# A change to a kernel

A Trainium2 kernel in Tile for eight cores. Each change is traced through the code before it is run; then its result is given, and at the end why.

## The inputs

From the reference program:

~~~python
kernel_name = 'mk_flamingo_gated_d1_seqx_r8_33b8e8'
~~~

The reference program's inputs, by name, type and shape, before any split over the cores:

~~~text
x: bfloat16 [32, 128, 128]
ctx_1024: bfloat16 [32, 128, 128]
g_xattn: bfloat16 [1]
g_ffn: bfloat16 [1]
L0_xattn_w_out: bfloat16 [128, 128]
L0_xattn_b_out: bfloat16 [128]
L0_ffn_Wg: bfloat16 [128, 8]
L0_ffn_W1: bfloat16 [8, 128, 512]
L0_ffn_b1: bfloat16 [8, 512]
L0_ffn_W2: bfloat16 [8, 512, 128]
L0_ffn_b2: bfloat16 [8, 128]
~~~

## The kernel

This version passes the check below. Parts that the changes do not touch are left out, as marked.

~~~python
import math
import concourse.bass as bass
from concourse import mybir
F32 = mybir.dt.float32
BF16 = mybir.dt.bfloat16
U32 = mybir.dt.uint32
I32 = mybir.dt.int32
ALU = mybir.AluOpType
ACT = mybir.ActivationFunctionType
AX = mybir.AxisListType
ALL = ("core_a", "core_b", "hbm")
def input_shard_spec():
    return {"x": (ALL, None, None), "ctx_1024": (ALL, None, None)}
def kernel(tc, ins, outs):
    nc = tc.nc
    x, ctx = ins["x"], ins["ctx_1024"]
    gx, gf = ins["g_xattn"], ins["g_ffn"]
    wo, bo = ins["L0_xattn_w_out"], ins["L0_xattn_b_out"]
    wg = ins["L0_ffn_Wg"]
    w1, b1 = ins["L0_ffn_W1"], ins["L0_ffn_b1"]
    w2, b2 = ins["L0_ffn_W2"], ins["L0_ffn_b2"]
    out = outs[0]
    SC = 1.0 / math.sqrt(128.0)
# ... lines 24 to 30 left out
    ):
        x_sb = cp.tile([128, 4, 128], BF16, name="x_sb")
        c_sb = cp.tile([128, 4, 128], BF16, name="c_sb")
# ... lines 34 to 36 left out
        w1_sb = cp.tile([128, 8, 512], BF16, name="w1_sb")
        w1_bc = cp.tile([128, 8, 512], BF16, name="w1_bc")
        w1f = cp.tile([128, 8, 512], BF16, name="w1f")
        w2_sb = cp.tile([128, 8, 4, 128], BF16, name="w2_sb")
        gs = cp.tile([128, 2], BF16, name="gs")
        wo_sb = cp.tile([128, 128], BF16, name="wo_sb")
        bo_sb = cp.tile([128, 128], BF16, name="bo_sb")
        wg_sb = cp.tile([128, 8], BF16, name="wg_sb")
        wg_bc = cp.tile([128, 8], BF16, name="wg_bc")
        b2_sb = cp.tile([8, 128], BF16, name="b2_sb")
        def load_w1(h):
            es = slice(4 * h, 4 * h + 4)
            nc.sync.dma_start(out=w1_sb[:, es, :], in_=w1[es].rearrange("e d f -> d e f"))
            nc.sync.dma_start(out=w1_bc[:, es, :], in_=w1[es, 127:128, :].rearrange("e d f -> d e f").broadcast_to([128, 4, 512]))
        nc.sync.dma_start(out=gs[:, 0:1], in_=gx[None, :].broadcast_to([128, 1]))
        nc.sync.dma_start(out=gs[:, 1:2], in_=gf[None, :].broadcast_to([128, 1]))
        nc.sync.dma_start(out=bo_sb[:], in_=bo[None, :].broadcast_to([128, 128]))
        nc.sync.dma_start(out=wo_sb[:], in_=wo[:, :])
        load_w1(0)
        nc.sync.dma_start(out=wg_sb[:], in_=wg[:, :])
        nc.sync.dma_start(out=wg_bc[:], in_=wg[127:128, :].broadcast_to([128, 8]))
        nc.sync.dma_start(out=w1f[127:128, :, :], in_=b1[None, :, :])
        load_w1(1)
        nc.sync.dma_start(out=b2_sb[:], in_=b2[:, :])
        for h in range(2):
            es = slice(4 * h, 4 * h + 4)
            nc.sync.dma_start(out=w2_sb[:, es], in_=w2[es].rearrange("e (p c) d -> p e c d", c=4))
        idx = cp.tile([128, 4], I32, name="idx")
        mm = cp.tile([128, 4], I32, name="mm")
        epst = cp.tile([128, 1], F32, name="epst")
        ident = cp.tile([128, 128], BF16, name="ident")
        mhalf = cp.tile([128, 1], F32, name="mhalf")
        dum = cp.tile([128, 128], BF16, name="dum")
        vaug = [cp.tile([128, 16, 9], BF16, name=f"va_{b}") for b in range(4)]
        xn2s = [cp.tile([128, 128], BF16, name=f"xn2_{b}") for b in range(4)]
        def constants():
            nc.vector.memset(dum[:], 0.0)
            nc.vector.memset(epst[:], 1e-5)
            nc.vector.memset(mhalf[:], -0.5)
            nc.vector.memset(onesm[:], 1.0)
            nc.vector.memset(mine[:], 0.0)
            nc.gpsimd.memset(ident[:], 0.0)
            nc.gpsimd.affine_select(out=ident[:], in_=ident[:], compare_op=ALU.not_equal, fill=1.0, base=0,
                                    pattern=[[-1, 128]], channel_multiplier=1)
            nc.gpsimd.iota(idx[:], pattern=[[0, 4]], base=0, channel_multiplier=1)
            nc.gpsimd.iota(mm[:], pattern=[[8, 4]], base=0, channel_multiplier=0)
            nc.vector.tensor_scalar(out=t1[:], in0=idx[:], scalar1=24, scalar2=None, op0=ALU.bitwise_and)
            nc.vector.tensor_tensor(out=msk[:], in0=t1[:], in1=mm[:], op=ALU.is_equal)
            for b in range(4):
                nc.gpsimd.memset(vaug[b][:, :, 8:9], 1.0)
            for b in range(4):
                nc.gpsimd.memset(xn2s[b][:, 127:128], 1.0)
            for b in range(4):
                nc.gpsimd.tensor_copy(out=vaug[b][:, :, 0:8], in_=c_sb[:, b].rearrange("p (h r) -> p h r", r=8))
        msk = cp.tile([128, 4], F32, name="msk")
        t1 = cp.tile([128, 4], I32, name="t1")
        th = cp.tile([128, 2], F32, name="th")
        wot = cp.tile([128, 128], BF16, name="wot")
        bot = cp.tile([128, 128], F32, name="bot")
        xb = cp.tile([128, 4, 128], F32, name="xb")
        wgf = cp.tile([128, 8], BF16, name="wgf")
        km0d = cp.tile([128, 2, 128], BF16, name="km0d")
        km0a = cp.tile([128, 2, 128], BF16, name="km0a")
        km1 = [cp.tile([128, 3, 128], BF16, name=f"km1_{m}") for m in range(4)]
        qt = {}
        xn = [cp.tile([128, 128], BF16, name=f"xn_{b}") for b in range(4)]
        mv = [cp.tile([128, 1, 2], F32, name="mv_0"), cp.tile([128, 3, 2], F32, name="mv_1")]
        rs = [cp.tile([128, 1], F32, name="rs_0"), cp.tile([128, 3], F32, name="rs_1")]
        onesm = cp.tile([128, 128], BF16, name="onesm")
        wide = cp.tile([128, 1], BF16, name="wide")
        mine = cp.tile([128, 16], F32, name="mine")
        every = cp.tile([128, 8, 16], F32, name="every")
        x_all = cp.tile([128, 8, 512], BF16, name="x_all")
        c_all = cp.tile([128, 8, 512], BF16, name="c_all")
        bad = cp.tile([128, 1], I32, name="bad")
        U = [dict() for _ in range(4)]
        def tp_tile(shape, dt, name):
            return ptp.tile(shape, dt, name=name, tag="tp")
        def y_tile():
            return py.tile([128, 128], F32, name="y_ps", tag="y")
        st = [cp.tile([128, 6], F32, name=f"st_{b}") for b in range(4)]
        def ln1_bn(b):
            nc.vector.bn_stats(out=st[b][:], in_=x_sb[:, b])
        def ln1_ag(b):
            nc.vector.bn_aggr(out=mv[min(b, 1)][:, max(b - 1, 0)], in_=st[b][:])
        def ln1_rstd(i):
            nc.scalar.activation(out=rs[i][:], in_=mv[i][:, :, 1], func=ACT.Ln, bias=epst[:])
            nc.scalar.activation(out=rs[i][:], in_=rs[i][:], func=ACT.Exp, scale=-0.5)
        def kprep_t(bs, pool, tag):
            kt_ps = pool.tile([128, 4, 128], BF16, name="kt_ps", tag=tag)
            for b in bs:
                nc.tensor.transpose(kt_ps[:, b], c_sb[:, b], ident[:])
            return kt_ps
        def kmask0(eng, kt_ps):
            if eng is nc.scalar:
                for m in range(2, 4):
                    nc.scalar.activation(out=km0a[:, m - 2], in_=kt_ps[:, 0], func=ACT.Copy, scale=msk[:, m:m + 1])
            else:
                nc.vector.tensor_tensor(out=km0d[:], in0=kt_ps[:, 0].unsqueeze(1).broadcast_to([128, 2, 128]),
                                        in1=msk[:, 0:2].unsqueeze(2).broadcast_to([128, 2, 128]), op=ALU.mult)
        def kmask1(kt_ps, m, eng):
            if eng is nc.scalar:
                nc.scalar.activation(out=km1[m][:], in_=kt_ps[:, 1:4], func=ACT.Copy, scale=msk[:, m:m + 1])
            else:
                nc.vector.tensor_scalar(out=km1[m][:], in0=kt_ps[:, 1:4], scalar1=msk[:, m:m + 1], scalar2=None, op0=ALU.mult)
        def lnq(b):
            i, j = min(b, 1), max(b - 1, 0)
            nc.vector.tensor_scalar(out=xn[b][:], in0=x_sb[:, b], scalar1=mv[i][:, j, 0:1], scalar2=rs[i][:, j:j + 1],
                                    op0=ALU.subtract, op1=ALU.mult)
        def qprep(bs, stage):
            if stage == 0:
                qt_ps = tp_tile([128, 4, 128], BF16, "qt_ps")
                for b in bs:
                    nc.tensor.transpose(qt_ps[:, b], xn[b][:], ident[:])
                qt["ps"] = qt_ps
                return
            qq = cp.tile([128, len(bs), 128], BF16, name=f"qt_{bs[0]}")
            nc.vector.tensor_copy(out=qq[:], in_=qt["ps"][:, bs[0]:bs[-1] + 1])
            for i, b in enumerate(bs):
                qt[b] = qq[:, i]
        def fold(eng, e, half=None):
            fs = slice(0, 512) if half is None else slice(256 * half, 256 * half + 256)
            eng.tensor_tensor(out=w1f[0:127, e, fs], in0=w1_sb[0:127, e, fs], in1=w1_bc[0:127, e, fs], op=ALU.subtract)
        D = {}
        def warm(n):
            for _ in range(n):
                nc.tensor.matmul(D["ps"][:, 0:128], lhsT=dum[:], rhs=dum[:], start=True, stop=True)
        def score_mm(j):
            b, gh = j // 2, j % 2
            u = U[b]
            s_ps = pbig.tile([128, 2, 4, 128], F32, name="s_ps", tag="big")
            for m in range(4):
                for g2 in range(2):
                    rows = slice(64 * gh + 32 * g2, 64 * gh + 32 * g2 + 32)
                    nc.tensor.matmul(s_ps[:, g2, m], lhsT=(km0d, km0a)[m // 2][rows, m % 2] if b == 0 else km1[m][rows, b - 1], rhs=qt[b][rows],
                                     start=True, stop=True, tile_position=(rows.start, 0))
            u["s", gh] = s_ps
        def exp(j):
            b, gh = j // 2, j % 2
            u = U[b]
            u["pt", gh] = wp.tile([128, 8, 128], BF16, name=f"pt{gh}")
            nc.scalar.activation(out=u["pt", gh][:].rearrange("p h q -> p (h q)"),
                                 in_=u["s", gh][:].rearrange("p g m q -> p (g m q)"), func=ACT.Exp, scale=SC)
        def av(j):
            b, gh = j // 2, j % 2
            u = U[b]
            if gh == 0:
                u["o_ps"] = py.tile([128, 16, 9], F32, name="o_ps", tag="y")
            for h in range(8):
                nc.tensor.matmul(u["o_ps"][:, 8 * gh + h], lhsT=u["pt", gh][:, h], rhs=vaug[b][:, 8 * gh + h],
                                 start=True, stop=True)
        def norm_r(b):
            u = U[b]
            u["rec"] = wp.tile([128, 16], F32, name="rec")
            nc.vector.reciprocal(out=u["rec"][:], in_=u["o_ps"][:, :, 8])
        def norm_m(b):
            u = U[b]
            u["o"] = wp.tile([128, 16, 8], BF16, name="o_sb")
            nc.vector.tensor_tensor(out=u["o"][:], in0=u["o_ps"][:, :, 0:8],
                                    in1=u["rec"][:].unsqueeze(2).broadcast_to([128, 16, 8]), op=ALU.mult)
        def norm(b):
            norm_r(b)
            norm_m(b)
        def proj_a(b):
            u = U[b]
            ot_ps = tp_tile([128, 128], BF16, "ot_ps")
            nc.tensor.transpose(ot_ps[:], u["o"][:].rearrange("p h r -> p (h r)"), ident[:])
            u["ot"] = wp.tile([128, 128], BF16, name="ot")
            nc.vector.tensor_copy(out=u["ot"][:], in_=ot_ps[:])
        def proj_x(b):
            u = U[b]
            p_ps = tp_tile([128, 128], F32, "p_ps")
            nc.tensor.matmul(p_ps[:], lhsT=u["ot"][:], rhs=wot[:], start=True, stop=True)
            u["x2"] = cp.tile([128, 128], F32, name=f"x2_{b}")
            nc.vector.tensor_tensor(out=u["x2"][:], in0=p_ps[:], in1=xb[:, b], op=ALU.add)
        def proj_n(b):
            u = U[b]
            u["st2"] = wp.tile([128, 6], F32, name="st2")
            nc.vector.bn_stats(out=u["st2"][:], in_=u["x2"][:])
        def proj_g(b):
            u = U[b]
            u["mv2"] = wp.tile([128, 2], F32, name="mv2")
            u["rs2"] = wp.tile([128, 1], F32, name="rs2")
            ve2 = wp.tile([128, 1], F32, name="ve2")
            nc.vector.bn_aggr(out=u["mv2"][:], in_=u["st2"][:])
            nc.gpsimd.tensor_tensor(out=ve2[:], in0=u["mv2"][:, 1:2], in1=epst[:], op=ALU.add)
            nc.gpsimd.tensor_tensor(out=u["rs2"][:], in0=ve2[:], in1=mhalf[:], op=ALU.pow)
        def proj_b(b):
            proj_x(b)
            proj_n(b)
            proj_g(b)
        def xnorm(b):
            u = U[b]
            nc.vector.tensor_scalar(out=xn2s[b][:, 0:127], in0=u["x2"][:, 0:127], scalar1=u["mv2"][:, 0:1],
                                    scalar2=u["rs2"][:], op0=ALU.subtract, op1=ALU.mult)
        def xtr(b):
            u = U[b]
            xt_ps = tp_tile([128, 128], BF16, "xt_ps")
            nc.tensor.transpose(xt_ps[:], xn2s[b][:], ident[:])
            u["xt"] = cp.tile([128, 128], BF16, name=f"xt_{b}")
            nc.vector.tensor_copy(out=u["xt"][:], in_=xt_ps[:])
        def route_a(b):
            u = U[b]
            l_ps = tp_tile([128, 8], F32, "l_ps")
            nc.tensor.matmul(l_ps[:], lhsT=u["xt"][:], rhs=wgf[:], start=True, stop=True)
            u["l"] = cp.tile([128, 8], F32, name=f"l_{b}")
            nc.vector.tensor_copy(out=u["l"][:], in_=l_ps[:])
        def route_m(b):
            u = U[b]
            u["mx"] = cp.tile([128, 8], F32, name=f"mx_{b}")
            nc.vector.max(out=u["mx"][:], in_=u["l"][:])
        def route_k(b):
            u = U[b]
            mask = cp.tile([128, 8], F32, name=f"mask_{b}")
            nc.vector.tensor_scalar(out=mask[:], in0=u["l"][:], scalar1=u["mx"][:, 1:2], scalar2=None, op0=ALU.is_ge)
            u["cnt"] = cp.tile([128, 8], BF16 if b == 3 else F32, name=f"cnt_{b}")
            if b > 0:
                nc.gpsimd.tensor_tensor(out=u["cnt"][:], in0=U[b - 1]["cnt"][:], in1=mask[:], op=ALU.add)
            else:
                u["cnt"] = mask
        def range_check():
            cmax = cp.tile([128, 1], F32, name="cmax")
            nc.vector.tensor_reduce(out=cmax[:], in_=c_sb[:].rearrange("p b d -> p (b d)"), axis=AX.X, op=ALU.max,
                                    apply_absolute_value=True)
            nc.vector.tensor_scalar(out=wide[:], in0=cmax[:], scalar1=16.0, scalar2=None, op0=ALU.is_gt)
        def count_exchange():
            ct_ps = tp_tile([128, 16], F32, "ct_ps")
            nc.tensor.matmul(ct_ps[:, 0:8], lhsT=onesm[:], rhs=U[3]["cnt"][:], start=True, stop=True)
            nc.tensor.matmul(ct_ps[:, 8:9], lhsT=onesm[:], rhs=wide[:], start=True, stop=True)
            nc.vector.tensor_copy(out=mine[:, 0:9], in_=ct_ps[:, 0:9])
            with tc.collective(replica_groups=[list(range(8))], shared_outs=[every[:]], sems=1) as cc:
                (recv,) = cc.sems
                cc.remote_dma_broadcast_einops(every[:], mine[:], remote_sem=recv, repeat="R p f -> S p R f")
                cc.wait_inc(recv, 16, acquire=[every[:]])
        def gather_inputs():
            with tc.collective(replica_groups=[list(range(8))], shared_outs=[x_all[:], c_all[:]], sems=1) as cc:
                (recv,) = cc.sems
                cc.remote_dma_broadcast_einops(x_all[:], x_sb[:].rearrange("p b d -> p (b d)"), remote_sem=recv,
                                               repeat="R p f -> S p R f")
                cc.remote_dma_broadcast_einops(c_all[:], c_sb[:].rearrange("p b d -> p (b d)"), remote_sem=recv,
                                               repeat="R p f -> S p R f")
                cc.wait_inc(recv, 32, acquire=[x_all[:], c_all[:]])
        def verdict():
            tot = cp.tile([128, 9], F32, name="tot9")
            nc.vector.tensor_reduce(out=tot[:], in_=every[:, :, 0:9].rearrange("p r e -> p e r"), axis=AX.X, op=ALU.add)
            top = cp.tile([128, 3], F32, name="top3")
            nc.vector.tensor_reduce(out=top[:, 0:1], in_=tot[:, 0:8], axis=AX.X, op=ALU.max)
            nc.vector.tensor_reduce(out=top[:, 1:2], in_=tot[:, 0:8], axis=AX.X, op=ALU.add)
            nc.vector.tensor_scalar(out=top[:, 1:2], in0=top[:, 1:2], scalar1=0.25, scalar2=None, op0=ALU.mult)
            nc.vector.tensor_scalar(out=top[:, 2:3], in0=tot[:, 8:9], scalar1=4096.0, scalar2=None, op0=ALU.mult)
            worst = cp.tile([128, 1], F32, name="worst")
            nc.vector.tensor_reduce(out=worst[:], in_=top[:], axis=AX.X, op=ALU.max)
            nc.vector.tensor_scalar(out=bad[:], in0=worst[:], scalar1=2048.1, scalar2=None, op0=ALU.is_gt)
        def route_n(b):
            u = U[b]
            u["nb"] = cp.tile([128, 1], F32, name=f"nb_{b}")
            nc.vector.tensor_scalar(out=u["nb"][:], in0=u["mx"][:, 0:1], scalar1=-0.5, scalar2=None, op0=ALU.mult)
        def route_t(b):
            u = U[b]
            u["tt"] = wp.tile([128, 8], F32, name="tt")
            nc.scalar.activation(out=u["tt"][:], in_=u["l"][:], func=ACT.Tanh, scale=0.5, bias=u["nb"][:])
        def r1(b):
            u = U[b]
            u["td"] = wp.tile([128, 8], F32, name="td")
            nc.vector.tensor_scalar(out=u["td"][:], in0=u["tt"][:], scalar1=-1.0, scalar2=1.0, op0=ALU.mult, op1=ALU.add)
        def r2(b):
            u = U[b]
            u["rd"] = wp.tile([128, 8], F32, name="rd")
            nc.vector.reciprocal(out=u["rd"][:], in_=u["td"][:])
        def r3(b):
            u = U[b]
            u["ex"] = wp.tile([128, 8], F32, name="ex")
            u["zz"] = wp.tile([128, 1], F32, name="zz")
            nc.vector.scalar_tensor_tensor(out=u["ex"][:], in0=u["tt"][:], scalar=1.0, in1=u["rd"][:], op0=ALU.add,
                                           op1=ALU.mult, accum_out=u["zz"][:])
        def r4(b):
            u = U[b]
            u["sel"] = wp.tile([128, 8], F32, name="sel")
            u["ps"] = wp.tile([128, 1], F32, name="ps")
            nc.vector.scalar_tensor_tensor(out=u["sel"][:], in0=u["l"][:], scalar=u["mx"][:, 1:2], in1=u["ex"][:],
                                           op0=ALU.is_ge, op1=ALU.mult, accum_out=u["ps"][:])
        def r5(b):
            u = U[b]
            u["den"] = wp.tile([128, 1], F32, name="den")
            nc.vector.scalar_tensor_tensor(out=u["den"][:], in0=u["zz"][:], scalar=1e-9, in1=u["ps"][:], op0=ALU.mult,
                                           op1=ALU.add)
        def r6(b):
            u = U[b]
            u["rden"] = wp.tile([128, 1], F32, name="rden")
            nc.vector.reciprocal(out=u["rden"][:], in_=u["den"][:])
        def r7(b):
            u = U[b]
            u["gg"] = cp.tile([128, 8], F32, name=f"gg_{b}")
            nc.vector.tensor_scalar(out=u["gg"][:], in0=u["sel"][:], scalar1=u["rden"][:], scalar2=th[:, 1:2],
                                    op0=ALU.mult, op1=ALU.mult)
            u["gg16"] = cp.tile([128, 8], BF16, name=f"gg16_{b}")
            nc.gpsimd.tensor_copy(out=u["gg16"][:], in_=u["gg"][:])
        def bias_a(b):
            u = U[b]
            gt_ps = tp_tile([8, 128], BF16, "gt_ps")
            nc.tensor.transpose(gt_ps[:], u["gg16"][:], ident[:])
            u["gt"] = wp.tile([8, 128], BF16, name="gt")
            nc.vector.tensor_copy(out=u["gt"][:], in_=gt_ps[:])
        def bias_b(b):
            u = U[b]
            bb_ps = tp_tile([128, 128], F32, "bb_ps")
            nc.tensor.matmul(bb_ps[:], lhsT=u["gt"][:], rhs=b2_sb[:], start=True, stop=True)
            nc.vector.tensor_tensor(out=u["acc"][:], in0=bb_ps[:], in1=u["acc"][:], op=ALU.add)
        oview = out.rearrange("b s d -> (b s) d").rearrange("(r u p) d -> p r u d", r=8, u=4)
        fin01 = cp.tile([128, 2, 128], BF16, name="fin01")
        fin2 = cp.tile([128, 1, 128], BF16, name="fin2")
        fin3 = cp.tile([128, 1, 128], BF16, name="fin3")
        fins = [fin01[:, 0], fin01[:, 1], fin2[:, 0], fin3[:, 0]]
        H = {}
        def mm1(k, warm=0):
            b, ep = k // 4, k % 4
            u = U[b]
            h_ps = pbig.tile([128, 2, 4, 128], F32, name="h_ps", tag="big")
            for _ in range(warm):
                nc.tensor.matmul(h_ps[:, 0, 0], lhsT=ident[:], rhs=ident[:], start=True, stop=True)
            for e2 in range(2):
                for c in range(4):
                    nc.tensor.matmul(h_ps[:, e2, c], lhsT=w1f[:, 2 * ep + e2].rearrange("p (f c) -> p c f", c=4)[:, c],
                                     rhs=u["xt"][:], start=True, stop=True)
            H[k] = h_ps
        def gelu(k):
            hs = wp.tile([128, 2, 4, 128], BF16, name="hs")
            nc.scalar.activation(out=hs[:].rearrange("p e c q -> p (e c q)"),
                                 in_=H[k][:].rearrange("p e c q -> p (e c q)"), func=ACT.Gelu)
            H[k] = hs
        def mm2(k, mid=()):
            b, ep = k // 4, k % 4
            u = U[b]
            hs = H[k]
            if ep == 0:
                u["acc"] = cp.tile([128, 128], F32, name=f"acc_{b}")
            y_ps = py.tile([128, 2, 128], F32, name="y_ps", tag="y")
            for e2 in range(2):
                e = 2 * ep + e2
                for c in range(4):
                    nc.tensor.matmul(y_ps[:, e2], lhsT=hs[:, e2, c], rhs=w2_sb[:, e, c], start=(c == 0), stop=(c == 3))
            for e2 in range(2):
                e = 2 * ep + e2
                nc.vector.scalar_tensor_tensor(out=fins[b] if e == 7 else u["acc"][:], in0=y_ps[:, e2],
                                               scalar=u["gg"][:, e:e + 1],
                                               in1=u["x2"][:] if e == 0 else u["acc"][:], op0=ALU.mult, op1=ALU.add)
                if e2 == 0:
                    for f in mid:
                        f()
        def exchange(fin, us):
            n = len(us)
            every = cp.tile([128, 8, n, 128], BF16, name=f"every_{us[0]}")
            with tc.collective(replica_groups=[list(range(8))], shared_outs=[every[:]], sems=1) as cc:
                (recv,) = cc.sems
                cc.remote_dma_broadcast_einops(every[:].rearrange("p r u d -> p r (u d)"), fin[:].rearrange("p u d -> p (u d)"),
                                               remote_sem=recv, repeat="R p f -> S p R f")
                cc.wait_inc(recv, 16, acquire=[every[:]])
            for i, uu in enumerate(us):
                nc.sync.dma_start(out=oview[:, :, uu], in_=every[:, :, i])
        EN = mybir.EngineType
        with tc.manual_schedule(engines={EN.PE, EN.Activation, EN.DVE, EN.Pool}):
            constants()
# ... lines 399 to 413 left out
            ln1_rstd(1)
            nc.scalar.activation(out=th[:], in_=gs[:], func=ACT.Exp, scale=2.0)
            kmask1(ka1, 2, nc.scalar)
            qprep([0], 0)
# ... lines 418 to 426 left out
            kmask1(kd1, 0, nc.vector)
            nc.vector.tensor_scalar(out=th[:], in0=th[:], scalar1=1.0, scalar2=None, op0=ALU.add)
            qprep([1, 2, 3], 1)
            nc.vector.reciprocal(out=th[:], in_=th[:])
            kmask1(kd1, 1, nc.vector)
            nc.vector.tensor_scalar(out=th[:], in0=th[:], scalar1=-2.0, scalar2=1.0, op0=ALU.mult, op1=ALU.add)
            kmask1(kd1, 3, nc.vector)
            nc.vector.tensor_scalar(out=bot[:], in0=bo_sb[:], scalar1=th[:, 0:1], scalar2=None, op0=ALU.mult)
            for b in range(4):
                nc.gpsimd.tensor_tensor(out=xb[:, b], in0=bot[:], in1=x_sb[:, b], op=ALU.add)
            fold(nc.gpsimd, 0, 0)
            fold(nc.gpsimd, 0, 1)
# ... lines 439 to 449 left out
            fold(nc.vector, 3)
            nc.gpsimd.tensor_tensor(out=wgf[:], in0=wg_sb[:], in1=wg_bc[:], op=ALU.subtract)
            fold(nc.gpsimd, 2, 0)
            fold(nc.gpsimd, 2, 1)
            exp(3)
            av(2)
            score_mm(4)
            proj_a(0)
            range_check()
            exp(4)
# ... lines 460 to 463 left out
            for e, h in ((4, 0), (4, 1)):
                fold(nc.gpsimd, e, h)
            exp(5)
            av(4)
            score_mm(6)
            proj_a(1)
            fold(nc.vector, 5)
            xnorm(0)
            exp(6)
            av(5)
            score_mm(7)
            xtr(0)
            proj_b(1)
            norm(2)
            for e, h in ((6, 0), (6, 1)):
                fold(nc.gpsimd, e, h)
            exp(7)
            nc.scalar.preload_act_table_set("gelu_and_others")
            av(6)
            route_a(0)
            mm1(0)
            route_m(0)
            route_n(0)
            xnorm(1)
            route_k(0)
            for e, h in ((7, 0), (7, 1)):
                fold(nc.gpsimd, e, h)
            route_t(0)
            av(7)
            mm1(1)
            D["ps"] = y_tile()
            warm(2)
            proj_a(2)
            xtr(1)
            warm(3)
            proj_x(2)
            warm(4)
            r1(0)
            norm_r(3)
            r2(0)
            norm_m(3)
            r3(0)
            proj_n(2)
            r4(0)
            proj_g(2)
            r5(0)
            r6(0)
            r7(0)
            def L(*fs):
                return [lambda f=f, b=b: f(b) for f, b in fs]
            MID = {
                1: L((proj_x, 3)),
                3: L((r4, 1)),
                5: L((xtr, 3)),
                7: L((r4, 2)),
            }
            POST = {
                0: L((route_a, 1), (proj_a, 3), (route_m, 1), (route_n, 1), (route_k, 1)),
                1: L((bias_a, 0), (xnorm, 2), (proj_n, 3)),
                2: L((r1, 1), (bias_b, 0), (r2, 1), (xtr, 2), (proj_g, 3), (r3, 1)),
                3: L((r5, 1), (r6, 1), (route_a, 2), (r7, 1), (route_m, 2), (xnorm, 3), (route_n, 2), (route_k, 2)),
                5: L((bias_a, 1)),
                6: L((r1, 2), (bias_b, 1), (r2, 2), (route_a, 3), (r3, 2), (route_m, 3), (route_n, 3), (route_k, 3)),
                7: L((r5, 2), (r6, 2), (r7, 2)),
                9: L((r1, 3), (bias_a, 2), (r2, 3)),
                10: L((r3, 3), (bias_b, 2), (r4, 3), (r5, 3)),
                11: L((r6, 3), (r7, 3)),
                13: L((bias_a, 3)),
                14: L((bias_b, 3)),
            }
            TANH = {2: 1, 6: 2, 9: 3}
            for k in range(16):
# ... lines 536 to 540 left out
                mm2(k, MID.get(k, ()))
                for f in POST.get(k, ()):
                    f()
                if k == 1:
                    gather_inputs()
                if k == 10:
                    count_exchange()
                if k == 13:
                    verdict()
                if k == 7:
                    exchange(fin01, [0, 1])
                elif k == 11:
                    exchange(fin2, [2])
                elif k == 15:
                    exchange(fin3, [3])
        def slow_path():
            xv = x_all[:].rearrange("p r (b d) -> p (r b) d", b=4)
            cv = c_all[:].rearrange("p r (b d) -> p (r b) d", b=4)
            x2a = cp.tile([128, 32, 128], F32, name="x2a")
            xta = cp.tile([128, 32, 128], BF16, name="xta")
            hota = cp.tile([128, 32, 16], F32, name="hota")
            gwa = cp.tile([128, 32, 4], F32, name="gwa")
            run = cp.tile([128, 16], F32, name="run")
            tri = cp.tile([128, 128], BF16, name="tri")
            io8 = cp.tile([128, 8], U32, name="io8")
            nc.gpsimd.iota(io8[:], pattern=[[1, 8]], base=0, channel_multiplier=0)
            nc.vector.memset(run[:], 0.0)
            nc.gpsimd.memset(tri[:], 1.0)
            nc.gpsimd.affine_select(out=tri[:], in_=tri[:], compare_op=ALU.is_gt, fill=0.0, base=0,
                                    pattern=[[1, 128]], channel_multiplier=-1)
            V = nc.vector
            def T(shape, dt, name):
                return sp.tile(shape, dt, name=name)
            def rstd(src, name):
                sst, smv = T([128, 6], F32, name + "st"), T([128, 2], F32, name + "mv")
                srs = T([128, 1], F32, name + "rs")
                V.bn_stats(out=sst[:], in_=src)
                V.bn_aggr(out=smv[:], in_=sst[:])
                V.tensor_scalar(out=srs[:], in0=smv[:, 1:2], scalar1=1e-5, scalar2=None, op0=ALU.add)
                nc.gpsimd.tensor_tensor(out=srs[:], in0=srs[:], in1=mhalf[:], op=ALU.pow)
                return smv, srs
            def flip(src, name):
                ps = tp_tile([128, 128], BF16, "flip_ps")
                nc.tensor.transpose(ps[:], src, ident[:])
                r = T([128, 128], BF16, name)
                V.tensor_copy(out=r[:], in_=ps[:])
                return r
            with tc.For_i(0, 32, 1) as i:
                xi, ci = T([128, 1, 128], BF16, "xi"), T([128, 1, 128], BF16, "ci")
                V.tensor_copy(out=xi[:], in_=xv[:, bass.ds(i, 1), :])
                V.tensor_copy(out=ci[:], in_=cv[:, bass.ds(i, 1), :])
# ... lines 592 to 596 left out
                for m in range(4):
                    V.tensor_scalar(out=skm[:, m], in0=sk[:], scalar1=msk[:, m:m + 1], scalar2=None, op0=ALU.mult)
                pe = T([128, 16, 128], BF16, "pe")
                dn = T([128, 16], F32, "dn")
                for gh in range(2):
                    s_ps = pbig.tile([128, 2, 4, 128], F32, name="ss_ps", tag="big")
                    for g2 in range(2):
                        rows = slice(64 * gh + 32 * g2, 64 * gh + 32 * g2 + 32)
                        nc.tensor.matmul(s_ps[:, g2].rearrange("p m k -> p (m k)"), lhsT=sq[rows],
                                         rhs=skm[rows].rearrange("p m k -> p (m k)"), start=True, stop=True,
                                         tile_position=(rows.start, 0))
                    nm = T([128, 8], F32, "nm")
                    V.tensor_reduce(out=nm[:], in_=s_ps[:].rearrange("p g m k -> p (g m) k"), axis=AX.X, op=ALU.max)
                    V.tensor_scalar(out=nm[:], in0=nm[:], scalar1=-SC, scalar2=None, op0=ALU.mult)
                    for h in range(8):
                        nc.scalar.activation(out=pe[:, 8 * gh + h], in_=s_ps[:, h // 4, h % 4], func=ACT.Exp, scale=SC,
                                             bias=nm[:, h:h + 1], accum_out=dn[:, 8 * gh + h:8 * gh + h + 1])
                so_ps = py.tile([128, 16, 8], F32, name="so_ps", tag="y")
                for h4 in range(4):
                    pt_ps = tp_tile([128, 4, 128], BF16, "pt_ps")
                    for h in range(4):
                        nc.tensor.transpose(pt_ps[:, h], pe[:, 4 * h4 + h], ident[:])
                    pt = T([128, 4, 128], BF16, "spt")
                    V.tensor_copy(out=pt[:], in_=pt_ps[:])
                    for h in range(4):
                        hh = 4 * h4 + h
                        nc.tensor.matmul(so_ps[:, hh], lhsT=pt[:, h], rhs=ci[:, 0, 8 * hh:8 * hh + 8], start=True, stop=True)
                V.reciprocal(out=dn[:], in_=dn[:])
                so = T([128, 16, 8], BF16, "so")
                V.tensor_tensor(out=so[:], in0=so_ps[:], in1=dn[:].unsqueeze(2).broadcast_to([128, 16, 8]), op=ALU.mult)
                sot = flip(so[:].rearrange("p h r -> p (h r)"), "sot")
                sp_ps = tp_tile([128, 128], F32, "sp_ps")
                nc.tensor.matmul(sp_ps[:], lhsT=sot[:], rhs=wot[:], start=True, stop=True)
                sx2 = T([128, 1, 128], F32, "sx2")
# ... lines 631 to 673 left out
            with tc.For_i(0, 32, 1) as i:
# ... lines 675 to 699 left out
                for e in range(8):
                    h_ps = pbig.tile([128, 4, 128], F32, name="sh_ps", tag="big")
# ... lines 702 to 706 left out
                    y_ps = py.tile([128, 128], F32, name="sy_ps", tag="y")
# ... lines 708 to 716 left out
~~~

## The check

Each version is built for the chip and then run in the instruction-level simulator with its race detector on. The run must end, and the outputs must be finite and agree with the reference within bounds. A version can fail by a data race, a semaphore race, a deadlock, NaN or inf, wrong values, a read of memory that it has not written, or a refusal by the build. The simulator fills memory that was never written with NaN and refuses most reads of bytes that still belong to an earlier tile. Tile gives a tile its slot at its first write; tiles of one tag take their slots in the order in which the code first writes them, while other ready work may be reordered; a deadlock over slots is found when the kernel is built.

## Change 1, to the kernel above

~~~diff
--- before.py
+++ after.py
@@ -74,7 +74,6 @@
             nc.vector.memset(epst[:], 1e-5)
             nc.vector.memset(mhalf[:], -0.5)
             nc.vector.memset(onesm[:], 1.0)
-            nc.vector.memset(mine[:], 0.0)
             nc.gpsimd.memset(ident[:], 0.0)
             nc.gpsimd.affine_select(out=ident[:], in_=ident[:], compare_op=ALU.not_equal, fill=1.0, base=0,
                                     pattern=[[-1, 128]], channel_multiplier=1)
@@ -103,9 +102,10 @@
         mv = [cp.tile([128, 1, 2], F32, name="mv_0"), cp.tile([128, 3, 2], F32, name="mv_1")]
         rs = [cp.tile([128, 1], F32, name="rs_0"), cp.tile([128, 3], F32, name="rs_1")]
         onesm = cp.tile([128, 128], BF16, name="onesm")
-        wide = cp.tile([128, 1], BF16, name="wide")
-        mine = cp.tile([128, 16], F32, name="mine")
-        every = cp.tile([128, 8, 16], F32, name="every")
+        mine = cp.tile([128, 10], BF16, name="mine")
+        every_c = cp.tile([128, 8, 10], BF16, name="every_c")
+        cnt = [cp.tile([128, 8], F32, name=f"cnt_{b}") for b in range(3)]
+        csum = cp.tile([128, 1], F32, name="csum")
         x_all = cp.tile([128, 8, 512], BF16, name="x_all")
         c_all = cp.tile([128, 8, 512], BF16, name="c_all")
         bad = cp.tile([128, 1], I32, name="bad")
@@ -247,27 +247,19 @@
             nc.vector.max(out=u["mx"][:], in_=u["l"][:])
         def route_k(b):
             u = U[b]
-            mask = cp.tile([128, 8], F32, name=f"mask_{b}")
-            nc.vector.tensor_scalar(out=mask[:], in0=u["l"][:], scalar1=u["mx"][:, 1:2], scalar2=None, op0=ALU.is_ge)
-            u["cnt"] = cp.tile([128, 8], BF16 if b == 3 else F32, name=f"cnt_{b}")
-            if b > 0:
-                nc.gpsimd.tensor_tensor(out=u["cnt"][:], in0=U[b - 1]["cnt"][:], in1=mask[:], op=ALU.add)
+            if b == 0:
+                nc.vector.tensor_scalar(out=cnt[0][:], in0=u["l"][:], scalar1=u["mx"][:, 1:2], scalar2=None, op0=ALU.is_ge)
             else:
-                u["cnt"] = mask
+                nc.vector.scalar_tensor_tensor(out=mine[:, 0:8] if b == 3 else cnt[b][:], in0=u["l"][:],
+                                               scalar=u["mx"][:, 1:2], in1=cnt[b - 1][:], op0=ALU.is_ge, op1=ALU.add,
+                                               **(dict(accum_out=csum[:]) if b == 3 else {}))
+        def route_c():
+            nc.vector.tensor_scalar(out=mine[:, 9:10], in0=csum[:], scalar1=-8.0, scalar2=4096.0, op0=ALU.add, op1=ALU.mult)
         def range_check():
             cmax = cp.tile([128, 1], F32, name="cmax")
             nc.vector.tensor_reduce(out=cmax[:], in_=c_sb[:].rearrange("p b d -> p (b d)"), axis=AX.X, op=ALU.max,
                                     apply_absolute_value=True)
-            nc.vector.tensor_scalar(out=wide[:], in0=cmax[:], scalar1=16.0, scalar2=None, op0=ALU.is_gt)
-        def count_exchange():
-            ct_ps = tp_tile([128, 16], F32, "ct_ps")
-            nc.tensor.matmul(ct_ps[:, 0:8], lhsT=onesm[:], rhs=U[3]["cnt"][:], start=True, stop=True)
-            nc.tensor.matmul(ct_ps[:, 8:9], lhsT=onesm[:], rhs=wide[:], start=True, stop=True)
-            nc.vector.tensor_copy(out=mine[:, 0:9], in_=ct_ps[:, 0:9])
-            with tc.collective(replica_groups=[list(range(8))], shared_outs=[every[:]], sems=1) as cc:
-                (recv,) = cc.sems
-                cc.remote_dma_broadcast_einops(every[:], mine[:], remote_sem=recv, repeat="R p f -> S p R f")
-                cc.wait_inc(recv, 16, acquire=[every[:]])
+            nc.vector.tensor_scalar(out=mine[:, 8:9], in0=cmax[:], scalar1=16.0, scalar2=4096.0, op0=ALU.is_gt, op1=ALU.mult)
         def gather_inputs():
             with tc.collective(replica_groups=[list(range(8))], shared_outs=[x_all[:], c_all[:]], sems=1) as cc:
                 (recv,) = cc.sems
@@ -276,16 +268,15 @@
                 cc.remote_dma_broadcast_einops(c_all[:], c_sb[:].rearrange("p b d -> p (b d)"), remote_sem=recv,
                                                repeat="R p f -> S p R f")
                 cc.wait_inc(recv, 32, acquire=[x_all[:], c_all[:]])
-        def verdict():
-            tot = cp.tile([128, 9], F32, name="tot9")
-            nc.vector.tensor_reduce(out=tot[:], in_=every[:, :, 0:9].rearrange("p r e -> p e r"), axis=AX.X, op=ALU.add)
-            top = cp.tile([128, 3], F32, name="top3")
-            nc.vector.tensor_reduce(out=top[:, 0:1], in_=tot[:, 0:8], axis=AX.X, op=ALU.max)
-            nc.vector.tensor_reduce(out=top[:, 1:2], in_=tot[:, 0:8], axis=AX.X, op=ALU.add)
-            nc.vector.tensor_scalar(out=top[:, 1:2], in0=top[:, 1:2], scalar1=0.25, scalar2=None, op0=ALU.mult)
-            nc.vector.tensor_scalar(out=top[:, 2:3], in0=tot[:, 8:9], scalar1=4096.0, scalar2=None, op0=ALU.mult)
+        def verdict_a():
+            tot = cp.tile([128, 10], BF16, name="tot")
+            nc.vector.tensor_reduce(out=tot[:], in_=every_c[:].rearrange("p r e -> p e r"), axis=AX.X, op=ALU.add)
+            U[0]["tot"] = tot
+        def verdict_b():
+            v_ps = tp_tile([128, 10], F32, "v_ps")
+            nc.tensor.matmul(v_ps[:], lhsT=onesm[:], rhs=U[0]["tot"][:], start=True, stop=True)
             worst = cp.tile([128, 1], F32, name="worst")
-            nc.vector.tensor_reduce(out=worst[:], in_=top[:], axis=AX.X, op=ALU.max)
+            nc.vector.tensor_reduce(out=worst[:], in_=v_ps[:], axis=AX.X, op=ALU.max)
             nc.vector.tensor_scalar(out=bad[:], in0=worst[:], scalar1=2048.1, scalar2=None, op0=ALU.is_gt)
         def route_n(b):
             u = U[b]
@@ -330,7 +321,8 @@
             nc.vector.tensor_scalar(out=u["gg"][:], in0=u["sel"][:], scalar1=u["rden"][:], scalar2=th[:, 1:2],
                                     op0=ALU.mult, op1=ALU.mult)
             u["gg16"] = cp.tile([128, 8], BF16, name=f"gg16_{b}")
-            nc.gpsimd.tensor_copy(out=u["gg16"][:], in_=u["gg"][:])
+            nc.vector.tensor_scalar(out=u["gg16"][:], in0=u["sel"][:], scalar1=u["rden"][:], scalar2=th[:, 1:2],
+                                    op0=ALU.mult, op1=ALU.mult)
         def bias_a(b):
             u = U[b]
             gt_ps = tp_tile([8, 128], BF16, "gt_ps")
@@ -342,11 +334,8 @@
             bb_ps = tp_tile([128, 128], F32, "bb_ps")
             nc.tensor.matmul(bb_ps[:], lhsT=u["gt"][:], rhs=b2_sb[:], start=True, stop=True)
             nc.vector.tensor_tensor(out=u["acc"][:], in0=bb_ps[:], in1=u["acc"][:], op=ALU.add)
-        oview = out.rearrange("b s d -> (b s) d").rearrange("(r u p) d -> p r u d", r=8, u=4)
-        fin01 = cp.tile([128, 2, 128], BF16, name="fin01")
-        fin2 = cp.tile([128, 1, 128], BF16, name="fin2")
-        fin3 = cp.tile([128, 1, 128], BF16, name="fin3")
-        fins = [fin01[:, 0], fin01[:, 1], fin2[:, 0], fin3[:, 0]]
+        oview = out.rearrange("(r u) (p t) d -> p r u (t d)", r=8, t=2)
+        fins = [cp.tile([128, 128], BF16, name=f"fin_{b}")[:] for b in range(4)]
         H = {}
         def mm1(k, warm=0):
             b, ep = k // 4, k % 4
@@ -368,31 +357,41 @@
             b, ep = k // 4, k % 4
             u = U[b]
             hs = H[k]
-            if ep == 0:
-                u["acc"] = cp.tile([128, 128], F32, name=f"acc_{b}")
             y_ps = py.tile([128, 2, 128], F32, name="y_ps", tag="y")
             for e2 in range(2):
                 e = 2 * ep + e2
                 for c in range(4):
                     nc.tensor.matmul(y_ps[:, e2], lhsT=hs[:, e2, c], rhs=w2_sb[:, e, c], start=(c == 0), stop=(c == 3))
+            if ep == 0:
+                u["acc"] = cp.tile([128, 128], F32, name=f"acc_{b}")
+                u["acb"] = cp.tile([128, 128], F32, name=f"acb_{b}")
             for e2 in range(2):
                 e = 2 * ep + e2
-                nc.vector.scalar_tensor_tensor(out=fins[b] if e == 7 else u["acc"][:], in0=y_ps[:, e2],
-                                               scalar=u["gg"][:, e:e + 1],
-                                               in1=u["x2"][:] if e == 0 else u["acc"][:], op0=ALU.mult, op1=ALU.add)
+                if e == 1:
+                    nc.vector.tensor_scalar(out=u["acb"][:], in0=y_ps[:, e2], scalar1=u["gg"][:, e:e + 1], scalar2=None,
+                                            op0=ALU.mult)
+                else:
+                    o = u["acb"] if e in (3, 5) else u["acc"]
+                    nc.vector.scalar_tensor_tensor(out=fins[b] if e == 7 else o[:], in0=y_ps[:, e2],
+                                                   scalar=u["gg"][:, e:e + 1],
+                                                   in1=u["x2"][:] if e == 0 else o[:], op0=ALU.mult, op1=ALU.add)
                 if e2 == 0:
                     for f in mid:
                         f()
-        def exchange(fin, us):
-            n = len(us)
-            every = cp.tile([128, 8, n, 128], BF16, name=f"every_{us[0]}")
-            with tc.collective(replica_groups=[list(range(8))], shared_outs=[every[:]], sems=1) as cc:
+        def join(b):
+            u = U[b]
+            nc.vector.tensor_tensor(out=u["acc"][:], in0=u["acc"][:], in1=u["acb"][:], op=ALU.add)
+        def exchange(b):
+            every = cp.tile([64, 8, 256], BF16, name=f"every_{b}")
+            outs_ = [every[:]] + ([every_c[:]] if b == 1 else [])
+            with tc.collective(replica_groups=[list(range(8))], shared_outs=outs_, sems=1) as cc:
                 (recv,) = cc.sems
-                cc.remote_dma_broadcast_einops(every[:].rearrange("p r u d -> p r (u d)"), fin[:].rearrange("p u d -> p (u d)"),
-                                               remote_sem=recv, repeat="R p f -> S p R f")
-                cc.wait_inc(recv, 16, acquire=[every[:]])
-            for i, uu in enumerate(us):
-                nc.sync.dma_start(out=oview[:, :, uu], in_=every[:, :, i])
+                cc.remote_dma_broadcast_einops(every[:].rearrange("p r (t d) -> p r t d", t=2), fins[b], remote_sem=recv,
+                                               repeat="R (p t) d -> S p R t d", sizes={"t": 2})
+                if b == 1:
+                    cc.remote_dma_broadcast_einops(every_c[:], mine[:], remote_sem=recv, repeat="R p f -> S p R f")
+                cc.wait_inc(recv, 16 * len(outs_), acquire=outs_)
+            nc.sync.dma_start(out=oview[:, :, b], in_=every[:])
         EN = mybir.EngineType
         with tc.manual_schedule(engines={EN.PE, EN.Activation, EN.DVE, EN.Pool}):
             constants()
@@ -485,7 +484,6 @@
             route_m(0)
             route_n(0)
             xnorm(1)
-            route_k(0)
             for e, h in ((7, 0), (7, 1)):
                 fold(nc.gpsimd, e, h)
             route_t(0)
@@ -513,23 +511,22 @@
                 return [lambda f=f, b=b: f(b) for f, b in fs]
             MID = {
                 1: L((proj_x, 3)),
-                3: L((r4, 1)),
                 5: L((xtr, 3)),
-                7: L((r4, 2)),
             }
             POST = {
-                0: L((route_a, 1), (proj_a, 3), (route_m, 1), (route_n, 1), (route_k, 1)),
+                0: L((route_a, 1), (proj_a, 3), (route_m, 1), (route_n, 1), (route_k, 0)),
                 1: L((bias_a, 0), (xnorm, 2), (proj_n, 3)),
-                2: L((r1, 1), (bias_b, 0), (r2, 1), (xtr, 2), (proj_g, 3), (r3, 1)),
-                3: L((r5, 1), (r6, 1), (route_a, 2), (r7, 1), (route_m, 2), (xnorm, 3), (route_n, 2), (route_k, 2)),
+                2: L((r1, 1), (bias_b, 0), (join, 0), (r2, 1), (xtr, 2), (proj_g, 3), (r3, 1)),
+                3: L((r4, 1), (r5, 1), (r6, 1), (route_a, 2), (r7, 1), (route_m, 2), (xnorm, 3), (route_n, 2), (route_k, 1)),
                 5: L((bias_a, 1)),
-                6: L((r1, 2), (bias_b, 1), (r2, 2), (route_a, 3), (r3, 2), (route_m, 3), (route_n, 3), (route_k, 3)),
-                7: L((r5, 2), (r6, 2), (r7, 2)),
-                9: L((r1, 3), (bias_a, 2), (r2, 3)),
-                10: L((r3, 3), (bias_b, 2), (r4, 3), (r5, 3)),
-                11: L((r6, 3), (r7, 3)),
-                13: L((bias_a, 3)),
-                14: L((bias_b, 3)),
+                6: L((r1, 2), (bias_b, 1), (join, 1), (r2, 2), (route_a, 3), (r3, 2), (route_m, 3), (route_n, 3),
+                     (route_k, 2), (route_k, 3)) + [route_c],
+                7: L((r4, 2), (r5, 2), (r6, 2), (r7, 2)),
+                9: L((r1, 3), (bias_a, 2), (r2, 3), (r3, 3)),
+                10: L((r4, 3), (bias_b, 2), (join, 2), (r5, 3), (r6, 3), (r7, 3)),
+                12: L((bias_a, 3)) + [verdict_a],
+                13: L((bias_b, 3)) + [verdict_b],
+                14: L((join, 3)),
             }
             TANH = {2: 1, 6: 2, 9: 3}
             for k in range(16):
@@ -541,18 +538,8 @@
                 mm2(k, MID.get(k, ()))
                 for f in POST.get(k, ()):
                     f()
-                if k == 1:
-                    gather_inputs()
-                if k == 10:
-                    count_exchange()
-                if k == 13:
-                    verdict()
-                if k == 7:
-                    exchange(fin01, [0, 1])
-                elif k == 11:
-                    exchange(fin2, [2])
-                elif k == 15:
-                    exchange(fin3, [3])
+                if k % 4 == 3:
+                    exchange(k // 4)
         def slow_path():
             xv = x_all[:].rearrange("p r (b d) -> p (r b) d", b=4)
             cv = c_all[:].rearrange("p r (b d) -> p (r b) d", b=4)
@@ -585,6 +572,7 @@
                 r = T([128, 128], BF16, name)
                 V.tensor_copy(out=r[:], in_=ps[:])
                 return r
+            gather_inputs()
             with tc.For_i(0, 32, 1) as i:
                 xi, ci = T([128, 1, 128], BF16, "xi"), T([128, 1, 128], BF16, "ci")
                 V.tensor_copy(out=xi[:], in_=xv[:, bass.ds(i, 1), :])
~~~

### Trace

1. Hunks, in order.
   - `constants()` loses the memset of `mine`.
   - `wide`, `mine [128,16] F32` and `every [128,8,16] F32` become `mine [128,10] BF16`, `every_c [128,8,10] BF16`, three F32 tiles `cnt` and `csum`.
   - `route_k` becomes a chain on DVE. `route_c` is new. `range_check` writes `mine[:, 8:9]`. `count_exchange` goes.
   - `verdict` splits into `verdict_a` (reduce into BF16 `tot`) and `verdict_b` (matmul into tag `tp`, then max and compare).
   - `r7` writes `gg16` on DVE.
   - `oview` and `fins` take new layouts.
   - `mm2` gains the second accumulator `acb`, and `join` adds it.
   - `exchange` is per block, with `every_b [64,8,256]`; block 1 also carries `every_c`.
   - The MID and POST tables move. `gather_inputs()` moves into `slow_path`.

2. Is every byte of `mine` written before it is sent? Columns 0:8 come from `route_k(3)` and column 9 from `route_c`, both in POST[6]. Column 8 comes from `range_check()`, called before `exp(4)`. The send is in `exchange(1)` at k=7. 8+1+1 = 10 columns, so the removed memset leaves no gap.

3. Count chain. `route_k(0)` is in POST[0], `route_k(1)` in POST[3], `route_k(2)` and `route_k(3)` in POST[6]. Block 1 has `route_a`/`route_m` in POST[0], block 2 in POST[3], and block 3 in POST[6] ahead of `route_k`. Each `in1=cnt[b - 1]` is therefore written earlier. The last instruction computes (l >= second max) + cnt[2], giving 0..4 per expert. Its `accum_out=csum` sums eight experts: 4 blocks x 2 = 8, so column 9 is 0 without ties and a positive multiple of 4096 where a tie selects more than two experts. The accumulator is F32. A same-engine read of an accumulator needs a semaphore; Tile's tracking supplies it, since `csum` is an operand of both instructions.

4. Verdict arithmetic. Over eight ranks a column reaches at most 32; column 8 reaches 8 x 4096 = 32768. Small integers and these multiples of 4096 are exact in bf16. The ones matmul sums 128 partitions in fp32, and the result is compared with 2048.1. The old threshold for an expert was the same total over all tokens. The old tie test, total/4 > 2048.1, is replaced by column 9. The values hold.

5. Does the builder take the reduction itself? The lines are `tot = cp.tile([128, 10], BF16, name="tot")` and `nc.vector.tensor_reduce(out=tot[:], in_=every_c[:].rearrange("p r e -> p e r"), axis=AX.X, op=ALU.add)`. This is an additive reduction with a 2-byte output. The stated check includes builder checks such as low-precision accumulation. Every additive `tensor_reduce` printed in the passing code wrote F32 (`tot9`, `top3`), and the other printed reductions are max into F32. No printed statement permits a low-precision sum. That these particular sums are exact is not something a dtype test can see.

6. Could the left-out lines 24 to 30 hold such a permission? `SC` is line 23 and `):` is line 31, so seven lines are hidden. The code uses six pools: `cp`, `wp`, `sp`, `ptp`, `pbig`, `py`. One `with (` line plus six pool lines fills seven. This is suggestive rather than proof, as the lines are not printed. The suspicion remains open and leans to a refusal.

7. Other low-precision outputs. `mine[:, 0:8]` is an elementwise BF16 output with an F32 accumulator. `fins` was BF16 before as well. `gg16` comes from `tensor_scalar` with two F32 pointer scalars, so the dtypes agree. None of these reduces into BF16.

8. `verdict_b`: `onesm` and `tot` are both BF16, and the output is 128x10 F32, 40 bytes inside one bank. DVE reads PSUM in `worst` as its single tensor input. GpSimd is not involved. This is legal for each engine.

9. Accumulators. k=0: e=0 writes `acc` from `x2`, and e=1 writes `acb` by `tensor_scalar`. k=1: e=2 adds to `acc`, e=3 to `acb`. k=2: e=4 to `acc`, e=5 to `acb`; POST[2] then runs `bias_b(0)` and `join(0)`. k=3: e=6 to `acc`, e=7 reads `acc` and writes `fins[0]`. Block 1 joins at k=6, block 2 at 10 and block 3 at 14, each after its e=5 and before its e=7. All eight experts are counted once.

10. Moved routing pieces. `r4(1)` at POST[3] follows `r3(1)` at POST[2], and `r7(1)` precedes mm2(4). `r4(2)` at POST[7] precedes mm2(8). For block 3, r3 is at 9 and r4 to r7 are at 10, before mm2(12). `bias_a(3)` at 12 reads `gg16` from 10, and `bias_b(3)` at 13 finds `acc` from k=12. `bias_b(2)` consumed `gt` at 10, so `gt` needs no second live slot.

11. Output layout. `fins[b]` row 2p+t goes to `every[p, R, t*128+d]`. `oview` splits 32 batches as r=8, u=4 and 128 tokens as (p t), so the store at u=b matches: p=0 holds rows 0 and 1, p=63 holds rows 126 and 127. The SBUF source has `(p t)` split. The Trainium skill's DMA page warns that a later dim stepping whole partitions mis-addresses. The printed call gives an einops pattern to the collective helper, and whether it splits the partitions into separate transfers is not printed. A second risk, less certain.

12. Semaphores of the collective. `exchange(1)` sends two broadcasts and waits for `16 * len(outs_)` = 32; the others wait for 16. `gather_inputs` had the same two-send, 32-wait form. `verdict_a` at k=12 comes after the acquire of `every_c` at k=7, so its read is ordered.

13. `gather_inputs()` now runs at the head of `slow_path`, before `xv` and `cv` are read in the loop. All cores compute the same `bad` from the same gathered counts, so they would enter together. The guard around `slow_path` is left out. The old `every`, `wide` and `U[3]["cnt"]` have no remaining printed reader.

14. Weighing. Values, initialization and order close on the printed lines. Two places stay open: the BF16 additive `tensor_reduce`, and the partition split inside the broadcast. The first would be met while the kernel is built, before any simulation, and seven hidden lines just fit the six pools with no room for a permission. The forecast is a refusal by the build at `verdict_a`. If that check does not fire, a pass is the likeliest result.

Verdict before the run: the build refuses it (chance of passing: 36 in 100).

### Result

The version was refused by the build.

~~~text
ValueError: Not accumulating in float32! This might be a precision bug. Fix or silence `with nc.allow_low_precision(reason=...):`
~~~

## Trying a fix

Step 5 found it. "Not accumulating in float32" fits `verdict_a`, whose additive `tensor_reduce` writes `tot`, a BF16 [128, 10] tile. The sum needs an F32 output; a separate elementwise copy then gives the matmul in `verdict_b` its BF16 operand. No other printed additive reduction has a BF16 result.

~~~diff
--- before.py
+++ after.py
@@ -270,6 +270,8 @@
                 cc.wait_inc(recv, 32, acquire=[x_all[:], c_all[:]])
         def verdict_a():
+            tot32 = cp.tile([128, 10], F32, name="tot32")
+            nc.vector.tensor_reduce(out=tot32[:], in_=every_c[:].rearrange("p r e -> p e r"), axis=AX.X, op=ALU.add)
             tot = cp.tile([128, 10], BF16, name="tot")
-            nc.vector.tensor_reduce(out=tot[:], in_=every_c[:].rearrange("p r e -> p e r"), axis=AX.X, op=ALU.add)
+            nc.vector.tensor_copy(out=tot[:], in_=tot32[:])
             U[0]["tot"] = tot
         def verdict_b():
~~~

The reduction now writes F32, and the copy to BF16 is elementwise and exact for counts up to 32 and the multiples of 4096. The new tile holds 40 bytes per partition. Two risks hidden so far remain: the `(p t)` split in the broadcast of `exchange`, and `gather_inputs()` inside the slow path. Both have consistent shapes and counts, so a pass is more likely than not. Chance of passing: 75 in 100.

The patched version passed the check.

The pass confirms the F32 sum and its copy, and that the check accepts the `(p t)` split and the moved `gather_inputs()`; it does not show that the inputs entered the slow path, and the patched version was not run on a chip. The patch cures the fault for the check: the sum is now written in F32. It gives up only a direct write to BF16, for one more DVE instruction and one small tile.

## Why change 1 failed

The rule comes from the message: the build refuses an additive `tensor_reduce` whose output is not float32 unless a permission for low precision is in force. Before the change the rank sums went into the F32 tile `tot9`, and their sum over the experts into the F32 tile `top3`. The test looks at the dtype: the refused sums, at most 32, 8 x 4096 and 192 x 4096 in their columns, are all exact in BF16.

On a chip. The build refuses this version, so no program exists and nothing reaches a chip.

The trace in hindsight. The forecast of a refusal was right. Step 5 decided it, by setting the BF16 `tot` beside the F32 outputs of the earlier additive reductions. It says more than the page does, though: the check as printed names only a refusal by the build, not low-precision accumulation, and it is the message that shows this rule.

Steps 6 and 14 rested on a guess about left-out lines, that six pools fill the seven hidden ones. The message settles that no permission was in force at the refused call, not what those lines hold. Step 11 left the `(p t)` split in the broadcast open; the patched version keeps that code and passed, so the check does not object to it. That says nothing about how the helper splits the partitions on a chip. Step 4 gives no bound for column 9, which can reach 192 x 4096; its conclusion that the values hold stands.

To carry over. When a change moves a sum into a narrower tile, look at the output dtype of each `tensor_reduce` with `ALU.add`: without `nc.allow_low_precision` around it, this builder refuses a BF16 output even where every sum is exact. Summing into F32 and copying to BF16 afterwards meets the rule.
